# A change to a kernel

A Trainium2 kernel in raw Bass. Each change is traced through the code before it is run; then its result is given, and at the end why.

## The inputs

From the reference program:

~~~python
kernel_name = 'mk_seq_postln_d4_jaxref_r8_10c649'
~~~

The reference program's inputs, by name, type and shape:

~~~text
L0_attn_x: float32 [2, 512, 256]
L0_attn_wq: float32 [256, 256]
L0_attn_wk: float32 [256, 256]
L0_attn_wv: float32 [256, 256]
L0_attn_wu: float32 [256, 256]
L0_attn_wo: float32 [256, 256]
L0_ffn_Wg: float32 [8, 256, 256]
L0_ffn_Wu: float32 [8, 256, 256]
L0_ffn_Wd: float32 [8, 256, 256]
L0_ffn_Ga: float32 [2, 256, 64]
L0_ffn_Gb: float32 [2, 64, 256]
L0_ffn_Ua: float32 [2, 256, 64]
L0_ffn_Ub: float32 [2, 64, 256]
L0_ffn_Da: float32 [2, 256, 64]
L0_ffn_Db: float32 [2, 64, 256]
L0_ffn_Wr: float32 [256, 8]
L0_ffn_temperature: float32 [1]
L1_attn_w_q: float32 [256, 2048]
L1_attn_w_kv: float32 [256, 1024]
L1_attn_w_dense: float32 [2048, 256]
L1_ffn_wg: float32 [32, 256]
L1_ffn_w1: float32 [32, 256, 96]
L1_ffn_v1: float32 [32, 256, 96]
L1_ffn_w2: float32 [32, 96, 256]
L2_attn_W_kvD: float32 [64, 256]
L2_attn_W_qD: float32 [64, 256]
L2_attn_W_kU: float32 [128, 64]
L2_attn_W_vU: float32 [256, 64]
L2_attn_W_qU: float32 [128, 64]
L2_attn_W_rk: float32 [128, 256]
L2_attn_W_rq: float32 [128, 64]
L2_attn_W_o: float32 [256, 256]
L2_ffn_w_up_q: int32 [1024, 256]
L2_ffn_w_up_scale: float32 [1024, 4]
L2_ffn_b_up: float32 [1024]
L2_ffn_w_up_lora_a: float32 [256, 16]
L2_ffn_w_up_lora_b: float32 [16, 1024]
L2_ffn_w_down_q: int32 [256, 1024]
L2_ffn_w_down_scale: float32 [256, 16]
L2_ffn_b_down: float32 [256]
L2_ffn_w_down_lora_a: float32 [1024, 16]
L2_ffn_w_down_lora_b: float32 [16, 256]
L3_attn_Wq: float32 [256, 2048]
L3_attn_Wk: float32 [256, 2048]
L3_attn_Wv: float32 [256, 2048]
L3_attn_Wo: float32 [2048, 256]
L3_attn_lambda_q1: float32 [64]
L3_attn_lambda_k1: float32 [64]
L3_attn_lambda_q2: float32 [64]
L3_attn_lambda_k2: float32 [64]
L3_attn_gn_weight: float32 [2048]
L3_attn_gn_bias: float32 [2048]
L3_ffn_w1: float32 [704, 256]
L3_ffn_w2: float32 [704, 256]
L3_ffn_w3: float32 [256, 704]
~~~

## The kernel

This version passes the check below. Parts that the changes do not touch are left out, as marked.

~~~python
import math
from contextlib import ExitStack
import concourse.bass as bass
from concourse import mybir
P = 128
F32 = mybir.dt.float32
BF16 = mybir.dt.bfloat16
I32 = mybir.dt.int32
F32R = mybir.dt.float32r
ALU = mybir.AluOpType
ACT = mybir.ActivationFunctionType
AX = mybir.AxisListType
D = 256
NT = 8
T = NT * P
DC = D // P
BATCH = 2
SEQ = T // BATCH
HALF = 512
QT = SEQ // P
# ... lines 21 to 25 left out
class Steps:
    def __init__(self, sem, base=0):
        self.sem, self.base, self.n = sem, base, 0
    def add(self, instruction):
# ... lines 30 to 34 left out
    def do(self, eng, instruction):
        self.add(instruction)
        self.wait(eng)
# ... lines 38 to 51 left out
    def sb(self, name, shape, dt=F32):
        return self.stack.enter_context(self.nc.sbuf_tensor(f"{self.name}_{name}", shape, dt))
    def sem(self, name):
        return self.nc.alloc_semaphore(f"{self.name}_{name}")
def product3(nc, out, stationary, moving, start, stop):
    (s_hi, s_lo), (m_hi, m_lo) = stationary, moving
    nc.tensor.matmul(out, s_hi, m_hi, start=start, stop=False)
    nc.tensor.matmul(out, s_hi, m_lo, start=False, stop=False)
    return nc.tensor.matmul(out, s_lo, m_hi, start=False, stop=stop)
# ... lines 61 to 70 left out
def keep_busy(nc, env, bank, n):
    for _ in range(n):
        nc.tensor.matmul(bank, env.identb[:], env.blank[:], start=True, stop=True)
class Closing:
    def __init__(self, nc, env, name, st, out, whole, acc, acc_ready, first_bank=0):
        self.nc, self.env, self.out, self.whole, self.acc, self.acc_ready = nc, env, out, whole, acc, acc_ready
        self.bank = env.bank[first_bank:first_bank + 4]
# ... lines 78 to 82 left out
        self.added, self.summed, self.aggregated, self.rooted = (st.sem(n) for n in ("added", "summed", "aggregated", "rooted"))
        self.inverted, self.shifted, self.normed, self.normed_act = (st.sem(n) for n in ("inverted", "shifted", "normed", "normed_act"))
# ... lines 85 to 87 left out
    def vector(self, dve):
        nc, env, x_tok = self.nc, self.env, self.env.x_tok
        for half in range(2):
            for t in range(4 * half, 4 * half + 5):
                if t < 4 * half + 4:
                    self.acc_ready(dve, t)
                    nc.vector.tensor_tensor(x_tok[:, t, :], self.acc(t), x_tok[:, t, :], ALU.add).then_inc(self.added, 1)
                if t > 4 * half:
                    dve.wait_ge(self.added, t)
                    nc.vector.bn_stats(self.stats[:, t - 1, :], x_tok[:, t - 1, :]).then_inc(self.summed, 1)
            dve.wait_ge(self.summed, 4 * half + 4)
            for t in range(4 * half, 4 * half + 4):
                nc.vector.bn_aggr(self.moments[:, t, :], self.stats[:, t, :]).then_inc(self.aggregated, 1)
        for half in range(2):
            tiles = slice(4 * half, 4 * half + 4)
            dve.wait_ge(self.rooted, half + 1)
            nc.vector.reciprocal(self.rstd[:, tiles], self.deviation[:, tiles]).then_inc(self.inverted, 1)
            dve.wait_ge(self.inverted, half + 1)
            nc.vector.scalar_tensor_tensor(self.shift[:, tiles], self.moments[:, tiles, 0], -1.0, self.rstd[:, tiles], ALU.mult,
                                           ALU.mult).then_inc(self.shifted, 1)
            for t in range(4 * half, 4 * half + 2):
                nc.vector.tensor_scalar(x_tok[:, t, :], x_tok[:, t, :], self.moments[:, t, 0:1], self.rstd[:, t:t + 1],
                                        ALU.subtract, ALU.mult).then_inc(self.normed, 1)
        if self.out is None:
            for half in range(2):
                cols = slice(half * HALF, (half + 1) * HALF)
                if self.whole:
                    dve.wait_ge(self.transposed, 2 * half + 2)
                    nc.vector.tensor_copy(env.x_feat[:, 1, cols], self.bank[2 * half + 1]).then_inc(self.whole_copied, 1)
                for c in range(DC):
                    dve.wait_ge(self.high_copied, 2 * half + c + 1)
                    nc.vector.tensor_tensor(env.x_lo[:, c, cols], env.x_feat[:, c, cols] if self.whole else self.bank[2 * half + c],
                                            env.x_hi[:, c, cols].bitcast(F32), ALU.subtract).then_inc(self.low_made, 1)
    def scalar(self, act):
        nc, env, x_tok = self.nc, self.env, self.env.x_tok
        for half in range(2):
            tiles = slice(4 * half, 4 * half + 4)
            act.wait_ge(self.aggregated, 4 * half + 4)
            nc.scalar.activation(self.deviation[:, tiles], self.moments[:, tiles, 1], ACT.Sqrt, bias=env.eps[:]).then_inc(self.rooted, 1)
        for half in range(2):
            act.wait_ge(self.shifted, half + 1)
            for t in range(4 * half + 2, 4 * half + 4):
                nc.scalar.activation(x_tok[:, t, :], x_tok[:, t, :], ACT.Identity, scale=self.rstd[:, t:t + 1],
                                     bias=self.shift[:, t:t + 1]).then_inc(self.normed_act, 1)
        if self.out is None:
            for half in range(2):
                cols = slice(half * HALF, (half + 1) * HALF)
                if self.whole:
                    act.wait_ge(self.transposed, 2 * half + 1)
                    nc.scalar.activation(env.x_feat[:, 0, cols], self.bank[2 * half], ACT.Copy).then_inc(self.feat_copied, 1)
                    act.wait_ge(self.feat_copied, half + 1)
                for c in range(DC):
                    if not self.whole:
                        act.wait_ge(self.transposed, 2 * half + c + 1)
                    elif c == 1:
                        act.wait_ge(self.whole_copied, half + 1)
                    nc.scalar.activation(env.x_hi[:, c, cols], env.x_feat[:, c, cols] if self.whole else self.bank[2 * half + c],
                                         ACT.Copy).then_inc(self.high_copied, 1)
    def tensor(self, pe, waiting=True):
        if self.out is None:
            if waiting:
                pe.wait_ge(self.added, 2)
                keep_busy(self.nc, self.env, self.bank[0], 10)
            for half in range(2):
                pe.wait_ge(self.normed, 2 * half + 2)
                pe.wait_ge(self.normed_act, 2 * half + 2)
                for c in range(DC):
                    for i in range(4):
                        last = self.nc.tensor.transpose(self.bank[2 * half + c][:, i * P:(i + 1) * P],
                                                        self.env.x_tok[:, 4 * half + i, c * P:(c + 1) * P], self.env.ident[:])
                    last.then_inc(self.transposed, 1)
            if waiting:
                keep_busy(self.nc, self.env, self.env.bank[7], 8)
    def sync(self, sp):
        if self.out is not None:
            for half in range(2):
                sp.wait_ge(self.normed, 2 * half + 2)
                sp.wait_ge(self.normed_act, 2 * half + 2)
                sp.dma_start(self.out[half * HALF:(half + 1) * HALF, :].rearrange("(t p) d -> p t d", p=P),
                             self.env.x_tok[:, 4 * half:4 * half + 4, :]).then_inc(self.stored, 16)
            sp.wait_ge(self.stored, 32)
def finish_layer(nc, env, name, nk, hidden, w, out=None, exact_w=False, whole=True, nxt=None):
    bank = env.bank
    SLOTS = min(nk, 4)
    with Stage(nc, name) as st:
        h_hi, h_lo = (st.sb(f"h_{n}", [P, SLOTS, T], F32R) for n in ("hi", "lo"))
        if not exact_w:
            w_hi, w_lo = (st.sb(f"w_{n}", [P, SLOTS, D], F32R) for n in ("hi", "lo"))
        h_high, w_high, h_split, w_split, used = (st.sem(n) for n in ("h_high", "w_high", "h_split", "w_split", "used"))
        projected = st.sem("projected")
        close = Closing(nc, env, name, st, out, whole, lambda t: bank[t][:, 0:D], lambda eng, t: eng.wait_ge(projected, t + 1))
        half_cols = lambda half: slice(half * HALF, (half + 1) * HALF)
        block = st.stack.enter_context(nc.Block())
        def wait_slot(eng, k):
            if k >= SLOTS:
                eng.wait_ge(used, k - SLOTS + 1)
        @block.tensor
        def _(pe):
            def product(k, t):
                tok, slot, start, stop = slice(t * P, (t + 1) * P), k % SLOTS, k == 0, k == nk - 1
# ... lines 188 to 203 left out
            for t in range(NT):
# ... lines 205 to 208 left out
                mm.then_inc(projected, 1)
            close.tensor(pe)
        @block.gpsimd
        def _(pool):
            if not exact_w:
                for k in range(nk):
                    pool.wait_ge(w_high, k + 1)
                    wait_slot(pool, k)
                    nc.gpsimd.tensor_tensor(w_lo[:, k % SLOTS], w[:, k, :], w_hi[:, k % SLOTS].bitcast(F32),
                                            ALU.subtract).then_inc(w_split, 1)
        @block.vector
        def _(dve):
            for k in range(nk):
                wait_slot(dve, k)
                for half in range(2):
                    dve.wait_ge(h_high, 2 * k + half + 1)
                    nc.vector.tensor_tensor(h_lo[:, k % SLOTS, half_cols(half)], hidden[:, k, half_cols(half)],
                                            h_hi[:, k % SLOTS, half_cols(half)].bitcast(F32), ALU.subtract).then_inc(h_split, 1)
            close.vector(dve)
        @block.scalar
        def _(act):
            for k in range(nk):
# ... lines 231 to 233 left out
                for half in range(2):
                    nc.scalar.activation(h_hi[:, k % SLOTS, half_cols(half)], hidden[:, k, half_cols(half)], ACT.Copy).then_inc(h_high, 1)
# ... lines 236 to 245 left out
        self.nc, self.env, self.name = nc, env, name
# ... lines 247 to 253 left out
        self.sem = {n: nc.alloc_semaphore(f"{self.name}_{n}") for n in self.SEMS}
# ... lines 255 to 270 left out
        sp.dma_start(t["before"][:], src["const_before"]).then_inc(self.sem["small_loaded"], 16)
# ... lines 272 to 279 left out
class GroupedPrefetch(Prefetch):
    HPG, HD, GROUPS = 4, 128, 4
    SHAPES = {"wq_g": ([P, DC, HPG * HD], F32), "wk_g": ([P, DC, HD], F32), "wv_g": ([P, DC, HD], F32),
              "wq_hi": ([P, DC, HPG * HD], F32R), "wq_lo": ([P, DC, HPG * HD], F32R),
              "wk_hi": ([P, DC, HD], F32R), "wk_lo": ([P, DC, HD], F32R), "zeros": ([P, 1, 1], F32)}
    SEMS = ("w_loaded", "zeroed", "w_rounded", "w_split")
    def load(self, sp, g=0):
# ... lines 287 to 289 left out
        sp.dma_start(self.t["wq_g"][:], wq[:, :, bass.ts(g, self.HPG * self.HD)]).then_inc(loaded, 16)
        sp.dma_start(self.t["wk_g"][:], wkv[:, :, bass.ts(g, self.HD)]).then_inc(loaded, 16)
        sp.dma_start(self.t["wv_g"][:], wkv[:, :, self.GROUPS * self.HD:][:, :, bass.ts(g, self.HD)]).then_inc(loaded, 16)
    def split(self, pool, g=0):
# ... lines 294 to 298 left out
        for n in "kq":
            raw = t[f"w{n}_g"]
            nc.gpsimd.tensor_tensor(t[f"w{n}_hi"][:], raw[:], t["zeros"][:].to_broadcast([P, DC, raw.shape[2]]), ALU.add).then_inc(rounded, 1)
        for i, n in enumerate("kq"):
            pool.wait_ge(rounded, g * 2 + (i + 1))
            nc.gpsimd.tensor_tensor(t[f"w{n}_lo"][:], t[f"w{n}_g"][:], t[f"w{n}_hi"][:].bitcast(F32), ALU.subtract).then_inc(self.sem["w_split"], 1)
    def split_part(self, pool, g, i):
        nc, t, rounded = self.nc, self.t, self.sem["w_rounded"]
        n = "kq"[i % 2]
        raw, high, low = (t[f"w{n}_{part}"] for part in ("g", "hi", "lo"))
        if i == 0:
            pool.wait_ge(self.sem["w_loaded"], g * 48 + 48)
        if i < 2:
            nc.gpsimd.tensor_tensor(high[:], raw[:], t["zeros"][:].to_broadcast([P, DC, raw.shape[2]]), ALU.add).then_inc(rounded, 1)
        else:
            pool.wait_ge(rounded, g * 2 + (i - 1))
            nc.gpsimd.tensor_tensor(low[:], raw[:], high[:].bitcast(F32), ALU.subtract).then_inc(self.sem["w_split"], 1)
# ... lines 316 to 329 left out
class LatentPrefetch(Prefetch):
    L = 64
# ... lines 332 to 356 left out
class LatentContext(Prefetch):
    SHAPES = {"ctx": ([P, DC, T], F32), "wo_t": ([P, DC, D], F32)}
class DifferentialPrefetch(Prefetch):
    HD = 128
    SHAPES = {"w": ([P, 2, 3, DC, HD], F32), "w_hi": ([P, 2, 2, DC, HD], F32R), "w_lo": ([P, 2, 2, DC, HD], F32R),
              "zeros": ([P, 1, 1], F32)}
    SEMS = ("w_loaded0", "w_loaded1", "zeroed", "w_rounded", "w_split")
    def load_head(self, sp, h, slot):
        for j, n in enumerate("kqv"):
            sp.dma_start(self.t["w"][:, slot, j], self.env.src[f"L3_attn_W{n}"].rearrange("(c p) e -> p c e", p=P)[:, :, bass.ts(h, self.HD)]
# ... lines 367 to 370 left out
    def split_head(self, pool, head, slot, loaded):
# ... lines 372 to 374 left out
        nc.gpsimd.tensor_tensor(wide(t["w_hi"][:, slot]), wide(t["w"][:, slot, 0:2]), t["zeros"][:].to_broadcast([P, 2 * DC, self.HD]),
                                ALU.add).then_inc(self.sem["w_rounded"], 1)
        pool.wait_ge(self.sem["w_rounded"], head + 1)
        nc.gpsimd.tensor_tensor(t["w_lo"][:, slot], t["w"][:, slot, 0:2], t["w_hi"][:, slot].bitcast(F32),
                                ALU.subtract).then_inc(self.sem["w_split"], 1)
# ... lines 380 to 395 left out
            sp.dma_start(nat[0:LAST, HC - 1, :], w[(HC - 1) * P:H, :]).then_inc(loaded, 16)
        sp.dma_start(self.t["w3_nat"][:], self.env.src["L3_ffn_w3"].rearrange("(c p) h -> p c h", p=P)).then_inc(self.sem["w_loaded2"], 16)
def linear_attention(nc, env, pre, nxt):
    bank, x_tok, ident, src = env.bank, env.x_tok, env.ident, env.src
    HEADS, HD = 16, 16
    names = ["L0_attn_wq", "L0_attn_wk", "L0_attn_wv", "L0_attn_wu", "L0_attn_wo"]
# ... lines 402 to 415 stand in the diff
        causal_f32 = st.sb("causal_f32", [P, P])
        with ExitStack() as inner:
            sem = lambda n: nc.alloc_semaphore(f"linatt_{n}")
            x_loaded = sem("x_loaded")
# ... lines 420 to 426 stand in the diff
            q_read = sem("q_read")
            kv_made = sem("kv_made")
            kv_read = sem("kv_read")
            u_made = sem("u_made")
            u_read = sem("u_read")
# ... lines 432 to 446 stand in the diff
                sp.dma_start(x_tok[:], src["L0_attn_x"].rearrange("b (t p) d -> p (b t) d", p=P)).then_inc(x_loaded, 16)
                for i, n in enumerate(names):
# ... lines 449 to 454 stand in the diff
                pool.dma_start(causal_f32[:], src["const_causal"]).then_inc(const_loaded, 16)
                pool.dma_start(env.head_mask[:], src["const_head_mask"]).then_inc(const_loaded, 16)
                nc.gpsimd.memset(env.blank[:], 0.0)
                nc.gpsimd.memset(env.eps[:], LN_EPS).then_inc(const_made, 1)
# ... lines 459 to 464 stand in the diff
                pe.wait_ge(const_loaded, 48)
                pe.wait_ge(x_loaded, 16)
                job = 0
                for c in range(DC):
                    for half in range(2):
                        for i in range(4):
                            last = nc.tensor.transpose(bank[job % 4][:, i * P:(i + 1) * P],
                                                       x_tok[:, 4 * half + i, c * P:(c + 1) * P], ident[:])
                        last.then_inc(transposed, 1)
                        job += 1
                for c, first in w_jobs:
                    pe.wait_ge(w_loaded[first // 2], 32)
                    pe.wait_ge(t_low_made, job - 3)
                    for i in range(4):
                        w, e = first + i // 2, i % 2
                        last = nc.tensor.transpose(bank[job % 4][:, i * P:(i + 1) * P],
                                                   w_nat[:, w, e, c * P:(c + 1) * P], ident[:])
                    last.then_inc(transposed, 1)
                    job += 1
                pe.wait_ge(w_loaded[2], 16)
                pe.wait_ge(t_low_made, job - 3)
                for i in range(4):
                    last = nc.tensor.transpose(bank[job % 4][:, i * P:(i + 1) * P],
                                               w_nat[:, 4, i % 2, (i // 2) * P:(i // 2 + 1) * P], ident[:])
# ... lines 489 to 495 stand in the diff
                    m, half = j // 2, j % 2
                    if j >= 2:
                        pe.wait_ge(q_read, j - 1)
                    for c in range(DC):
                        last = product3(nc, bank[j % 2][:], w_parts(c, slice(m * P, (m + 1) * P)),
                                        x_parts(c, slice(half * HALF, (half + 1) * HALF)), start=c == 0, stop=c == 1)
                    last.then_inc(q_made, 1)
                for t in range(NT):
                    if t >= 2:
                        pe.wait_ge(kv_read, t - 1)
                        pe.wait_ge(u_read, t - 1)
                    for c in range(DC):
                        last = product3(nc, bank[2 + t % 2][:], x_parts(c, slice(t * P, (t + 1) * P)),
                                        w_parts(c, slice(D, 3 * D)), start=c == 0, stop=c == 1)
                    last.then_inc(kv_made, 1)
                    for c in range(DC):
                        last = product3(nc, bank[4 + t % 2][:, 0:D], x_parts(c, slice(t * P, (t + 1) * P)),
# ... lines 513 to 516 left out
                    for c in range(DC):
                        for i in range(QT):
                            t = b * QT + i
                            last = nc.tensor.matmul(bank[6][:, (2 * b + c) * P:(2 * b + c + 1) * P],
                                                    k_tok[:, t, c * P:(c + 1) * P], v_tok[:, t, c * P:(c + 1) * P],
                                                    start=i == 0, stop=i == QT - 1)
                last.then_inc(outer_made, 1)
# ... lines 524 to 542 stand in the diff
                for c in range(DC):
                    for half in range(2):
                        act.wait_ge(transposed, job + 1)
                        nc.scalar.activation(env.x_hi[:, c, half * HALF:(half + 1) * HALF], bank[job % 4][:],
                                             ACT.Copy).then_inc(t_copied_act, 1)
                        job += 1
                for c, first in w_jobs:
                    act.wait_ge(transposed, job + 1)
                    nc.scalar.activation(w_hi[:, c, first * D:(first + 2) * D], bank[job % 4][:],
# ... lines 552 to 559 stand in the diff
                    nc.scalar.activation(q_feat[:, m, half * HALF:(half + 1) * HALF], bank[j % 2][:], ACT.Relu,
                                         scale=0.25).then_inc(q_read, 1)
# ... lines 562 to 577 stand in the diff
                parts = [(env.x_hi, env.x_lo, c, slice(half * HALF, (half + 1) * HALF)) for c in range(DC) for half in range(2)]
                parts += [(w_hi, w_lo, c, slice(first * D, (first + 2) * D)) for c, first in w_jobs]
# ... lines 580 to 585 stand in the diff
                    nc.vector.tensor_copy(v_tok[:, t, :], bank[2 + t % 2][:, D:2 * D]).then_inc(kv_read, 1)
                dve.wait_ge(outer_made, 1)
                nc.vector.tensor_tensor(kv[:].rearrange("p b c e -> p (b c) e"),
# ... lines 589 to 617 stand in the diff
    steps.do(dve, nc.vector.tensor_copy(parts[:, :, :, 1], rest))
    steps.do(dve, nc.vector.tensor_tensor(rest, rest, parts[:, :, :, 1], ALU.subtract))
    nc.vector.tensor_copy(parts[:, :, :, 2], rest).then_inc(made, 1)
class GatedExperts:
    LAG = 3
    def __init__(self, nc, env, st, name, ch, groups, load_inc, wb_slots, scaled_slots, w_nat=None, w_loaded=None):
        self.nc, self.env, self.CH, self.K, self.groups, self.load_inc = nc, env, ch, 2 * ch, groups, load_inc
# ... lines 625 to 629 left out
        self.gate = st.sb("gate", [P, 2, HALF])
        self.scaled = st.sb("scaled", [P, scaled_slots, T])
        self.wb = st.sb("wb", [P, wb_slots, T])
        self.h_hi = st.sb("h_hi", [P, 2, T], F32R)
        self.h_lo = st.sb("h_lo", [P, 2, T], F32R)
        self.d_hi = st.sb("d_hi", [P, 2, D], F32R)
        self.d_lo = st.sb("d_lo", [P, 2, D], F32R)
        self.zeros = st.sb("zeros", [P, HALF], BF16)
# ... lines 638 to 642 left out
        self.gate_read, self.mult, self.weighted = st.sem("gate_read"), st.sem("mult"), st.sem("weighted")
        self.h_high, self.h_split, self.d_high, self.d_split = (st.sem(n) for n in ("h_high", "h_split", "d_high", "d_split"))
        self.used, self.acc_made = st.sem("used"), st.sem("acc_made")
        self.acc = lambda t: env.bank[4 + t // 2][:, t % 2 * D:(t % 2 + 1) * D]
        self.close = Closing(nc, env, name, st, None, True, self.acc, lambda eng, t: eng.wait_ge(self.acc_made, t // 2 + 1))
    def turns(self, eng, turn):
# ... lines 649 to 651 left out
        with eng.Fori(1, n - 1) as i:
# ... lines 653 to 660 left out
    def wait_weights(self, eng, i, q):
        slot = q // self.CH % 2
        eng.wait_ge(self.w_loaded[slot], i * self.load_inc + (q // self.K + 1) * self.load_inc)
# ... lines 664 to 669 left out
    def split_low(self, dve, k, i, q):
# ... lines 671 to 673 left out
        self.nc.vector.tensor_tensor(self.w_lo[:, q % 2], self.weights(q), self.w_hi[:, q % 2].bitcast(F32),
                                     ALU.subtract).then_inc(self.w_split, 1)
    def hidden_high(self, act, k, q):
# ... lines 677 to 679 left out
        self.nc.scalar.activation(self.h_hi[:, q % 2], self.scaled[:, q % self.scaled_slots], ACT.Copy).then_inc(self.h_high, 1)
# ... lines 681 to 684 left out
    def down_low(self, pool, k, q, down_w):
# ... lines 686 to 688 left out
        self.nc.gpsimd.tensor_tensor(self.d_lo[:, q % 2:q % 2 + 1], down_w(k), self.d_hi[:, q % 2:q % 2 + 1].bitcast(F32),
                                     ALU.subtract).then_inc(self.d_split, 1)
    def hidden_low(self, dve, k, q):
# ... lines 692 to 694 left out
        self.nc.vector.tensor_tensor(self.h_lo[:, q % 2], self.scaled[:, q % self.scaled_slots], self.h_hi[:, q % 2].bitcast(F32),
                                     ALU.subtract).then_inc(self.h_split, 1)
    def scalar_program(self, act, down_w, after):
        def turn(k, i, q, last):
            for half in range(2):
# ... lines 700 to 702 left out
                self.nc.scalar.activation(self.gate[:, half, :], self.env.bank[2 * half], ACT.Silu).then_inc(self.gate_read, 1)
# ... lines 704 to 715 left out
        self.close.scalar(act)
    def vector_program(self, dve, between, clear=True):
        def turn(k, i, q, last):
            for half in range(2):
# ... lines 720 to 723 left out
                self.nc.vector.tensor_tensor(self.scaled[:, q % self.scaled_slots, half * HALF:(half + 1) * HALF], self.gate[:, half, :],
# ... lines 725 to 753 left out
        nc, env = self.nc, self.env
# ... lines 755 to 797 left out
def golden_experts(nc, env, pre, nxt):
    bank, x_feat, ident, src = env.bank, env.x_feat, env.ident, env.src
# ... lines 800 to 804 left out
    with Stage(nc, "golden") as st:
        w_router, temperature, before, lora_a, lora_b = (pre.t[n] for n in ("w_router", "temperature", "before", "lora_a", "lora_b"))
# ... lines 807 to 812 left out
        b_hi, b_lo = (st.sb(f"b_{n}", [P, 3, NL, D], F32R) for n in ("hi", "lo"))
# ... lines 814 to 827 left out
        sem = lambda n: nc.alloc_semaphore(f"golden_{n}")
# ... lines 829 to 873 left out
        def _(pool):
# ... lines 875 to 878 left out
            nc.gpsimd.tensor_tensor(b_lo[:], lora_b[:], b_hi[:].bitcast(F32), ALU.subtract).then_inc(b_low, 1)
# ... lines 880 to 927 left out
        def _(act):
            act.wait_ge(vec, 1)
            act.wait_ge(logits_made, 1)
            nc.scalar.activation(inh[:].rearrange("p t e -> p (t e)"), bank[4][:, 0:NT * E], ACT.Sigmoid,
                                 scale=inv_temp[:]).then_inc(inhibited, 1)
# ... lines 933 to 1023 left out
def grouped_attention(nc, env, pre, nxt):
    bank, x_feat, src = env.bank, env.x_feat, env.src
    HEADS, GROUPS, HD = 16, 4, 128
    HPG = HEADS // GROUPS
# ... lines 1028 to 1030 left out
    with Stage(nc, "gqa") as st:
# ... lines 1032 to 1036 left out
        with Stage(nc, "gqa_att") as at:
            q_hi, q_lo = (at.sb(f"q_{n}", [P, HPG, T], F32R) for n in ("hi", "lo"))
            k_hi, k_lo = (at.sb(f"k_{n}", [P, T], F32R) for n in ("hi", "lo"))
            v_hi, v_lo = (at.sb(f"v_{n}", [P, NT, HD], F32R) for n in ("hi", "lo"))
            PACKED = QT * (QT + 1) // 2 * P
            probs = at.sb("probs", [P, 2, PACKED])
            pt_hi, pt_lo = (at.sb(f"pt_{n}", [P, PACKED], F32R) for n in ("hi", "lo"))
# ... lines 1044 to 1053 left out
            inverted, probs_ready = sem("inverted"), sem("probs_ready")
# ... lines 1055 to 1188 left out
            def _(dve):
# ... lines 1190 to 1199 left out
                def lower_projection(g, j):
                    kind, h, half = jobs[j]
                    cols, tiles = slice(half * HALF, (half + 1) * HALF), slice(4 * half, 4 * half + 4)
# ... lines 1203 to 1238 left out
def top8_experts(nc, env, pre, nxt):
    bank, x_feat, ident, src = env.bank, env.x_feat, env.ident, env.src
    E, F = 32, 96
    EG = 4
    GROUPS = E // EG
# ... lines 1244 to 1369 left out
def latent_attention(nc, env, pre, nxt):
    bank, x_feat, ident, src = env.bank, env.x_feat, env.ident, env.src
    HEADS, HD, L = 16, 16, 64
# ... lines 1373 to 1386 left out
    with Stage(nc, "mla") as st:
        wo_t, ctx = nxt.t["wo_t"], nxt.t["ctx"]
        with Stage(nc, "mla_att") as at:
# ... lines 1390 to 1394 left out
            table = at.sb("table", [P, 1])
# ... lines 1396 to 1398 left out
            parts = at.sb("parts", [P, 2, 2, 2, T], F32R)
# ... lines 1400 to 1419 left out
            ctx_made, ctx_read, inverted = at.sem("ctx_made"), at.sem("ctx_read"), at.sem("inverted")
# ... lines 1421 to 1424 left out
            half_cols = lambda half: slice(half * HALF, (half + 1) * HALF)
# ... lines 1426 to 1568 left out
            def _(act):
# ... lines 1570 to 1575 left out
                for half in range(2):
                    act.wait_ge(latent_made, half + 1)
                    nc.scalar.activation(latent[:, half * HALF:(half + 1) * HALF], bank[4 + half], ACT.Copy,
                                         scale=latent_scale[:]).then_inc(latent_read, 1)
# ... lines 1580 to 1615 left out
            def _(dve):
# ... lines 1617 to 1653 left out
                def invert(p, chunks):
                    if p:
                        dve.wait_ge(ctx_read, p)
                    dve.wait_ge(ctx_made, p + 1)
                    for i in chunks:
                        nc.vector.reciprocal(inv[:, i * P:(i + 1) * P], bank[6][:, i * P:(i + 1) * P]).then_inc(inverted, 1)
# ... lines 1660 to 1680 left out
def four_bit_ffn(nc, env, pre, nxt):
    bank, x_tok, ident, src = env.bank, env.x_tok, env.ident, env.src
# ... lines 1683 to 1685 left out
    ctx, wo_t = pre.t["ctx"], pre.t["wo_t"]
    with Stage(nc, "q4") as st:
        down_t = st.sb("down_t", [P, HC, D])
        hidden = st.sb("hidden", [P, HC, T])
        with Stage(nc, "q4_up") as up:
            ctx_hi, ctx_lo = (up.sb(f"ctx_{n}", [P, DC, T], F32R) for n in ("hi", "lo"))
            wo_hi, wo_lo = (up.sb(f"wo_{n}", [P, DC, D], F32R) for n in ("hi", "lo"))
            zeros = up.sb("zeros", [P, HALF], BF16)
            up_hi, up_lo = (up.sb(f"up_{n}", [P, DC, H], F32R) for n in ("hi", "lo"))
# ... lines 1695 to 1711 left out
            cleared, ctx_high, wo_high, ctx_split, wo_split, projected = (
# ... lines 1713 to 1716 left out
            acc = lambda t: bank[4 + t // 2][:, t % 2 * D:(t % 2 + 1) * D]
            close = Closing(nc, env, "fin4", up, None, False, acc, lambda eng, t: eng.wait_ge(projected, t // 2 + 1), first_bank=4)
# ... lines 1719 to 1754 left out
            def _(pe):
# ... lines 1756 to 1778 left out
                for t in range(NT):
                    tok = slice(t * P, (t + 1) * P)
# ... lines 1781 to 1874 left out
def differential_attention(nc, env, pre, nxt):
    bank, psum, x_feat, ident, src = env.bank, env.psum, env.x_feat, env.ident, env.src
    HEADS, DH = 16, 64
    HD = 2 * DH
    LAMBDA_INIT = 0.8
# ... lines 1880 to 1882 left out
    with Stage(nc, "diff") as st:
# ... lines 1884 to 1889 left out
        with Stage(nc, "diff_att") as at:
# ... lines 1891 to 1896 left out
            wv_hi, wv_lo = (at.sb(f"wv_{n}", [P, DC, 2 * HD], F32R) for n in ("hi", "lo"))
# ... lines 1898 to 1914 left out
            inverted, ratioed, mixed_made = sem("inverted"), sem("ratioed"), sem("mixed_made")
# ... lines 1916 to 2219 left out
        with Stage(nc, "diff_norm") as no:
            w_hi, w_lo = (no.sb(f"w_{n}", [P, HEADS, D], F32R) for n in ("hi", "lo"))
            h_hi, h_lo = (no.sb(f"h_{n}", [P, 2, T], F32R) for n in ("hi", "lo"))
# ... lines 2223 to 2225 left out
            shift_hi, shift_lo = (no.sb(f"shift_{n}", [P, D], F32R) for n in ("hi", "lo"))
# ... lines 2227 to 2231 left out
            table = no.sb("table", [P, 1])
            gn_made, gn_read, vec, rooted, normed = (no.sem(n) for n in ("gn_made", "gn_read", "vec", "spread_rooted", "head_normed"))
# ... lines 2234 to 2237 left out
            acc = lambda t: bank[4 + t // 2][:, t % 2 * D:(t % 2 + 1) * D]
            close = Closing(nc, env, "fin6", no, env.out if env.last == 7 else None, False, acc,
# ... lines 2240 to 2300 left out
            def _(pe):
# ... lines 2302 to 2307 left out
                def transposes(h):
                    pe.wait_ge(normed, h + 1)
                    for half in range(2):
                        n = 2 * h + half
                        if half:
                            pe.wait_ge(normed_act, h + 1)
                        if n >= 4:
                            pe.wait_ge(h_low, n - 3)
                        elif n == 3:
                            pe.wait_ge(gn_read, 1)
                        for k in range(4):
                            last = nc.tensor.transpose(bank[n % 4][:, k * P:(k + 1) * P], ctx_tok[:, 4 * half + k, h, :], ident[:])
                        last.then_inc(feat_made, 1)
                def product(h, t):
                    tok = slice(t * P, (t + 1) * P)
# ... lines 2323 to 2344 left out
            def _(act):
# ... lines 2346 to 2349 left out
                nc.scalar.activation(gn[:].rearrange("p i h -> p (i h)"), bank[3][:, 0:2 * HEADS], ACT.Copy,
                                     scale=1.0 - LAMBDA_INIT).then_inc(gn_read, 1)
# ... lines 2352 to 2354 left out
                def normalise(h):
                    for t in ACT_TILES:
                        n = h * NT + t
                        last = nc.scalar.activation(ctx_tok[:, t, h, :], ctx_tok[:, t, h, :], ACT.Identity,
                                                    scale=var[:, n:n + 1], bias=spread[:, n:n + 1])
# ... lines 2360 to 2385 left out
def ternary_ffn(nc, env, pre, nxt):
    bank, ident, src = env.bank, env.ident, env.src
# ... lines 2388 to 2391 left out
    with Stage(nc, "tern") as st:
# ... lines 2393 to 2397 left out
        gate = st.sb("gate", [P, 2, HALF])
# ... lines 2399 to 2402 left out
        with ExitStack() as inner:
            sem = lambda n: inner.enter_context(nc.semaphore(f"tern_{n}"))
            filled, cleared, summed, total_made, vec, quantised = (sem(n) for n in ("filled", "cleared", "summed", "total_made", "vec", "quantised"))
            w_made, w_read, summed_act = sem("w_made"), sem("w_read"), sem("summed_act")
            x1_made, x2_made, gated, multiplied = sem("x1_made"), sem("x2_made"), sem("gated"), sem("multiplied")
# ... lines 2408 to 2519 left out
def program(nc, src, out, last=8):
    env = Env()
    env.golden = (1.0 / math.e, 0.5 - math.log(4.0 / 3.0), 0.5)
    env.src, env.out, env.last = src, out.rearrange("b s d -> (b s) d"), last
    with ExitStack() as keep:
        sb = lambda n, shape, dt=F32: keep.enter_context(nc.sbuf_tensor(n, shape, dt))
        env.x_tok = sb("x_tok", [P, NT, D])
        env.x_feat = sb("x_feat", [P, DC, T])
        env.x_hi = sb("x_hi", [P, DC, T], F32R)
        env.x_lo = sb("x_lo", [P, DC, T], F32R)
        env.ident = sb("ident", [P, P])
        env.head_mask = sb("head_mask", [P, P])
        env.identb = sb("identb", [P, P], BF16)
        env.causal = sb("causal", [P, P], BF16)
        env.eps = sb("eps", [P, 1])
        env.blank = sb("blank", [P, HALF], BF16)
        env.psum = keep.enter_context(nc.psum_tensor("psum", [P, 8, 512], F32))
        env.bank = [env.psum[:, i, :] for i in range(8)]
# ... lines 2538 to 2572 left out
def kernel(**inputs):
# ... lines 2574 to 2578 left out
    for name, a in {**inputs, **constants()}.items():
        arrays[f"in_{name}"] = np.ascontiguousarray(a)
        src[name] = nc.dram_tensor(f"in_{name}", a.shape, mybir.dt.from_np(arrays[f"in_{name}"].dtype),
# ... lines 2582 to 2586 left out
~~~

## The check

Each version is built for the chip and then run in the instruction-level simulator with its race detector on. The run must end, and the outputs must be finite and agree with the reference within bounds. A version can fail by a data race, a semaphore race, a deadlock, NaN or inf, wrong values, a read of memory that it has not written, or a refusal by the build. The simulator fills memory that was never written with NaN and refuses most reads of bytes that still belong to an earlier tile.

## Change 1, to the kernel above

~~~diff
--- before.py
+++ after.py
@@ -402,14 +402,15 @@
     with Stage(nc, "linatt") as st:
         w_nat = st.sb("w_nat", [P, 5, DC, D])
         w_hi, w_lo = (st.sb(f"w_{n}", [P, DC, 4 * D], F32R) for n in ("hi", "lo"))
-        wo_t = st.sb("wo_t", [P, DC, D])
+        wo_hi, wo_lo = (st.sb(f"wo_{n}", [P, DC, D], F32R) for n in ("hi", "lo"))
         q_feat = st.sb("q_feat", [P, DC, T])
         k_tok = st.sb("k_tok", [P, NT, D])
         v_tok = st.sb("v_tok", [P, NT, D])
         u_tok = st.sb("u_tok", [P, NT, D])
         o_tok = st.sb("o_tok", [P, NT, D])
         o_sq = st.sb("o_sq", [P, NT, D])
-        o_feat = st.sb("o_feat", [P, DC, T])
+        o_hi, o_lo = (st.sb(f"o_{n}", [P, DC, T], F32R) for n in ("hi", "lo"))
+        table = st.sb("table", [P, 1])
         kv = st.sb("kv", [P, BATCH, DC, P])
         norm = st.sb("norm", [P, NT * HEADS])
         rnorm = st.sb("rnorm", [P, NT * HEADS])
@@ -420,7 +421,7 @@
             const_loaded = sem("const_loaded")
             const_made = sem("const_made")
             w_loaded = [sem(f"w_loaded{i}") for i in range(3)]
-            transposed = sem("transposed")
+            transposed = sem("head_transposed")
             t_copied_act = sem("t_copied_act")
             t_low_made = sem("t_low_made")
             q_made = sem("q_made")
@@ -432,15 +433,24 @@
             outer_made = sem("outer_made")
             outer_read = sem("outer_read")
             o_made = sem("o_made")
-            o_read = sem("o_read")
             squared = sem("squared")
-            summed = sem("summed")
-            rooted = sem("rooted")
+            summed = sem("head_summed")
+            rooted = sem("head_rooted")
             scaled = sem("scaled")
             gated = sem("gated")
             vec = sem("vec")
             o_transposed = sem("o_transposed")
-            o_copied = sem("o_copied")
+            o_high, o_low = sem("o_high"), sem("o_low")
+            inverted, u_scaled, projected = sem("head_inverted"), sem("u_scaled"), sem("projected")
+            acc = lambda t: bank[4 + t // 2][:, t % 2 * D:(t % 2 + 1) * D]
+            close = Closing(nc, env, "fin0", st, env.out if env.last == 1 else None, True, acc,
+                            lambda eng, t: eng.wait_ge(projected, t // 2 + 1))
+            o_pair = lambda b: bank[b]
+            o_of = lambda t: bank[t // 2][:, t % 2 * D:(t % 2 + 1) * D]
+            of_heads = lambda a: a.rearrange("p (h e) -> p h e", e=HD)
+            rnorm_of = lambda t: rnorm[:, t * HEADS:(t + 1) * HEADS].unsqueeze(2).to_broadcast([P, HEADS, HD])
+            half_norm = lambda half: slice(half * QT * HEADS, (half + 1) * QT * HEADS)
+            half_cols = lambda half: slice(half * HALF, (half + 1) * HALF)
             block = inner.enter_context(nc.Block())
             @block.sync
             def _(sp):
@@ -449,6 +459,7 @@
                     sp.dma_start(w_nat[:, i], src[n].rearrange("(c p) d -> p c d", p=P)).then_inc(w_loaded[i // 2], 16)
                 if nxt:
                     nxt.load(sp)
+                close.sync(sp)
             @block.gpsimd
             def _(pool):
                 pool.dma_start(env.ident[:], src["const_ident"]).then_inc(const_loaded, 16)
@@ -459,6 +470,11 @@
                 pool.wait_ge(const_loaded, 48)
                 nc.gpsimd.tensor_copy(env.identb[:], env.ident[:]).then_inc(const_made, 1)
                 nc.gpsimd.tensor_copy(env.causal[:], causal_f32[:]).then_inc(const_made, 1)
+                pool.wait_ge(u_read, NT)
+                for half in range(2):
+                    pool.wait_ge(inverted, half + 1)
+                    for t in range(4 * half + 1, 4 * half + 4):
+                        nc.gpsimd.tensor_tensor(of_heads(u_tok[:, t, :]), of_heads(u_tok[:, t, :]), rnorm_of(t), ALU.mult).then_inc(u_scaled, 1)
             w_jobs = [(c, 2 * pair) for pair in range(2) for c in range(DC)]
             @block.tensor
             def _(pe):
@@ -489,7 +505,7 @@
                 last.then_inc(transposed, 1)
                 job += 1
                 pe.wait_ge(t_copied_act, job)
-                pe.wait_ge(t_low_made, job - 1)
+                pe.wait_ge(t_low_made, job)
                 x_parts = lambda c, cols: (env.x_hi[:, c, cols], env.x_lo[:, c, cols])
                 w_parts = lambda c, cols: (w_hi[:, c, cols], w_lo[:, c, cols])
                 for j in range(4):
@@ -524,19 +540,38 @@
                 pe.wait_ge(outer_read, 1)
                 pe.wait_ge(q_read, 4)
                 for t in range(NT):
-                    if t >= 2:
-                        pe.wait_ge(o_read, t - 1)
                     for c in range(DC):
-                        last = nc.tensor.matmul(bank[t % 2][:, c * P:(c + 1) * P], q_feat[:, c, t * P:(t + 1) * P],
+                        last = nc.tensor.matmul(o_of(t)[:, c * P:(c + 1) * P], q_feat[:, c, t * P:(t + 1) * P],
                                                 kv[:, t // QT, c, :], start=True, stop=True)
-                    last.then_inc(o_made, 1)
-                for j in range(4):
-                    half, c = j // 2, j % 2
+                    if t % 2:
+                        last.then_inc(o_made, 1)
+                pe.wait_ge(u_read, NT)
+                pe.wait_ge(const_made, 2)
+                keep_busy(nc, env, bank[7], 10)
+                for b in range(4, 8):
+                    nc.tensor.matmul(bank[b], env.identb[:], env.blank[:], start=True, stop=False)
+                def transposes(half):
                     pe.wait_ge(gated, 4 * half + 4)
-                    for i in range(4):
-                        last = nc.tensor.transpose(bank[2 + j][:, i * P:(i + 1) * P],
-                                                   o_tok[:, 4 * half + i, c * P:(c + 1) * P], ident[:])
-                    last.then_inc(o_transposed, 1)
+                    for c in range(DC):
+                        for i in range(4):
+                            last = nc.tensor.transpose(bank[2 * half + c][:, i * P:(i + 1) * P],
+                                                       o_tok[:, 4 * half + i, c * P:(c + 1) * P], ident[:])
+                        last.then_inc(o_transposed, 1)
+                def products(tiles):
+                    pe.wait_ge(o_low, 2 * (tiles[0] // 4) + 2)
+                    for t in tiles:
+                        tok = slice(t * P, (t + 1) * P)
+                        for c in range(DC):
+                            last = product3(nc, acc(t), (o_hi[:, c, tok], o_lo[:, c, tok]), (wo_hi[:, c], wo_lo[:, c]), start=False,
+                                            stop=t % 2 == 1 and c == DC - 1)
+                        if t % 2:
+                            last.then_inc(projected, 1)
+                transposes(0)
+                products((0, 1))
+                transposes(1)
+                products((2, 3))
+                products((4, 5, 6, 7))
+                close.tensor(pe)
             @block.scalar
             def _(act):
                 job = 0
@@ -552,8 +587,7 @@
                                          ACT.Copy).then_inc(t_copied_act, 1)
                     job += 1
                 act.wait_ge(transposed, job + 1)
-                nc.scalar.activation(wo_t[:], bank[job % 4][:].rearrange("p (c e) -> p c e", c=DC),
-                                     ACT.Copy).then_inc(t_copied_act, 1)
+                nc.scalar.activation(wo_hi[:].rearrange("p c e -> p (c e)"), bank[job % 4][:], ACT.Copy).then_inc(t_copied_act, 1)
                 for j in range(4):
                     m, half = j // 2, j % 2
                     act.wait_ge(q_made, j + 1)
@@ -562,16 +596,24 @@
                 for t in range(NT):
                     act.wait_ge(u_made, t + 1)
                     nc.scalar.activation(u_tok[:, t, :], bank[4 + t % 2][:, 0:D], ACT.Silu).then_inc(u_read, 1)
-                for t in range(NT):
-                    act.wait_ge(o_read, t + 1)
-                    nc.scalar.activation(o_sq[:, t, :], o_tok[:, t, :], ACT.Square).then_inc(squared, 1)
-                act.wait_ge(summed, NT)
-                nc.scalar.activation(norm[:], norm[:], ACT.Sqrt, scale=1.0 / HD).then_inc(rooted, 1)
-                for j in range(4):
-                    half, c = j // 2, j % 2
-                    act.wait_ge(o_transposed, j + 1)
-                    nc.scalar.activation(o_feat[:, c, half * HALF:(half + 1) * HALF], bank[2 + j][:],
-                                         ACT.Copy).then_inc(o_copied, 1)
+                act.wait_ge(const_made, 1)
+                nc.scalar.activation(table[:], env.eps[:], ACT.Sqrt)
+                def square(b):
+                    act.wait_ge(o_made, b + 1)
+                    nc.scalar.activation(o_sq[:, 2 * b:2 * b + 2, :].rearrange("p t d -> p (t d)"), o_pair(b), ACT.Square).then_inc(squared, 1)
+                def root(half):
+                    act.wait_ge(summed, 2 * half + 2)
+                    nc.scalar.activation(norm[:, half_norm(half)], norm[:, half_norm(half)], ACT.Sqrt, scale=1.0 / HD).then_inc(rooted, 1)
+                for b in range(3):
+                    square(b)
+                root(0)
+                square(3)
+                root(1)
+                for half in range(2):
+                    for c in range(DC):
+                        act.wait_ge(o_transposed, 2 * half + c + 1)
+                        nc.scalar.activation(o_hi[:, c, half_cols(half)], bank[2 * half + c], ACT.Copy).then_inc(o_high, 1)
+                close.scalar(act)
             @block.vector
             def _(dve):
                 dve.wait_ge(const_made, 1)
@@ -580,6 +622,10 @@
                 for job, (hi, lo, c, cols) in enumerate(parts):
                     dve.wait_ge(t_copied_act, job + 1)
                     nc.vector.tensor_tensor(lo[:, c, cols], bank[job % 4], hi[:, c, cols].bitcast(F32), ALU.subtract).then_inc(t_low_made, 1)
+                job = len(parts)
+                dve.wait_ge(t_copied_act, job + 1)
+                nc.vector.tensor_tensor(wo_lo[:].rearrange("p c e -> p (c e)"), bank[job % 4],
+                                        wo_hi[:].bitcast(F32).rearrange("p c e -> p (c e)"), ALU.subtract).then_inc(t_low_made, 1)
                 for t in range(NT):
                     dve.wait_ge(kv_made, t + 1)
                     nc.vector.tensor_scalar(k_tok[:, t, :], bank[2 + t % 2][:, 0:D], 0.0, 0.25, ALU.max, ALU.mult)
@@ -589,29 +635,45 @@
                                         bank[6][:].rearrange("p (g e) -> p g e", g=4),
                                         env.head_mask[:].unsqueeze(1).to_broadcast([P, 4, P]),
                                         ALU.mult).then_inc(outer_read, 1)
-                for t in range(NT + 1):
-                    if t < NT:
-                        dve.wait_ge(o_made, t + 1)
-                        nc.vector.tensor_copy(o_tok[:, t, :], bank[t % 2][:, 0:D]).then_inc(o_read, 1)
-                    if t > 0:
-                        dve.wait_ge(squared, t)
-                        nc.vector.tensor_reduce(norm[:, (t - 1) * HEADS:t * HEADS],
-                                                o_sq[:, t - 1, :].rearrange("p (h e) -> p h e", e=HD), AX.X,
-                                                ALU.add).then_inc(summed, 1)
+                def sums(b):
+                    dve.wait_ge(squared, b + 1)
+                    nc.vector.tensor_reduce(norm[:, b * 2 * HEADS:(b + 1) * 2 * HEADS],
+                                            o_sq[:, 2 * b:2 * b + 2, :].rearrange("p t (h e) -> p (t h) e", e=HD), AX.X,
+                                            ALU.add).then_inc(summed, 1)
                 steps = Steps(vec)
-                dve.wait_ge(rooted, 1)
-                steps.do(dve, nc.vector.tensor_scalar(norm[:], norm[:], 1e-12, None, ALU.max))
-                steps.do(dve, nc.vector.reciprocal(rnorm[:], norm[:]))
+                def invert(half):
+                    dve.wait_ge(rooted, half + 1)
+                    steps.do(dve, nc.vector.tensor_scalar(norm[:, half_norm(half)], norm[:, half_norm(half)], 1e-12, None, ALU.max))
+                    nc.vector.reciprocal(rnorm[:, half_norm(half)], norm[:, half_norm(half)]).then_inc(inverted, 1)
+                def gate_first(half):
+                    t = 4 * half
+                    dve.wait_ge(inverted, half + 1)
+                    nc.vector.tensor_tensor(of_heads(o_tok[:, t, :]), of_heads(o_of(t)), rnorm_of(t), ALU.mult).then_inc(scaled, 1)
+                    dve.wait_ge(scaled, half + 1)
+                    nc.vector.tensor_tensor(o_tok[:, t, :], o_tok[:, t, :], u_tok[:, t, :], ALU.mult).then_inc(gated, 1)
+                def gate(t):
+                    dve.wait_ge(u_scaled, t // 4 * 3 + t % 4)
+                    nc.vector.tensor_tensor(o_tok[:, t, :], o_of(t), u_tok[:, t, :], ALU.mult).then_inc(gated, 1)
+                def lower(half):
+                    for c in range(DC):
+                        dve.wait_ge(o_high, 2 * half + c + 1)
+                        nc.vector.tensor_tensor(o_lo[:, c, half_cols(half)], bank[2 * half + c], o_hi[:, c, half_cols(half)].bitcast(F32),
+                                                ALU.subtract).then_inc(o_low, 1)
+                for b in range(3):
+                    sums(b)
+                invert(0)
+                sums(3)
                 dve.wait_ge(u_read, NT)
-                for t in range(NT + 1):
-                    if t < NT:
-                        heads = o_tok[:, t, :].rearrange("p (h e) -> p h e", e=HD)
-                        nc.vector.tensor_tensor(heads, heads, rnorm[:, t * HEADS:(t + 1) * HEADS].unsqueeze(2).to_broadcast([P, HEADS, HD]),
-                                                ALU.mult).then_inc(scaled, 1)
-                    if t > 0:
-                        dve.wait_ge(scaled, t)
-                        nc.vector.tensor_tensor(o_tok[:, t - 1, :], o_tok[:, t - 1, :], u_tok[:, t - 1, :], ALU.mult).then_inc(gated, 1)
-        finish_layer(nc, env, "fin0", DC, o_feat, wo_t, out=env.out if env.last == 1 else None)
+                gate_first(0)
+                for t in (1, 2, 3):
+                    gate(t)
+                invert(1)
+                gate_first(1)
+                lower(0)
+                for t in (5, 6, 7):
+                    gate(t)
+                lower(1)
+                close.vector(dve)
 def split_in_three(steps, dve, nc, parts, value, rest, made):
     steps.do(dve, nc.vector.tensor_copy(parts[:, :, :, 0], value))
     steps.do(dve, nc.vector.tensor_tensor(rest, value, parts[:, :, :, 0], ALU.subtract))
~~~

### Trace

1. The hunks, in order.
 - Buffers: `wo_t` becomes `wo_hi`, `wo_lo` (F32R [P,2,256]); `o_feat` becomes `o_hi`, `o_lo` (F32R [P,2,1024]); `table` [P,1] is new.
 - Semaphore strings: "transposed", "summed" and "rooted" gain the prefix "head_"; `o_read` and `o_copied` go; `o_high`, `o_low`, `inverted`, `u_scaled` and `projected` come.
 - `close = Closing(..., st, ...)` now lives in the linatt stage, with `acc` in banks 4 to 7.
 - sync: `close.sync`. gpsimd: six in-place scalings of `u_tok`.
 - tensor: the `t_low_made` wait goes from 8 to 9; o products go to banks 0 to 3; banks 4 to 7 are zeroed; transposes, products and `close.tensor` follow.
 - scalar: `wo_hi`, a Sqrt on `eps`, squares from PSUM, roots per half, `o_hi`, close.
 - vector: `wo_lo`, sums per pair, `invert`, gates, `lower`, close. `finish_layer` is removed.

2. Names. Do the new stage-mates collide? `Closing` makes "added", "summed", "aggregated", "rooted", "inverted", "shifted", "normed", "normed_act" through `st.sem`, so they become "linatt_summed" and so on. The local ones are "linatt_head_summed", "linatt_head_rooted", "linatt_head_inverted" and "linatt_head_transposed". The remaining `Closing` names are left out, but `transposed` is the one renamed here. No visible clash.

3. Space. `wo` grows by 2 KiB and `o` by 8 KiB. The nested stage that vanishes held `h_hi`, `h_lo` (2 slots × 4 KiB × 2 = 16 KiB) and `w_hi`, `w_lo` (4 KiB) on top of linatt. The peak falls, and the semaphore count falls too.

4. Head transposes. Jobs 0 to 3 are x, 4 to 7 are w, and job 8 is wo in bank 0. Before job 8 the PE waits `t_low_made` 5, which is vector job 4, the previous bank 0 reader. ACT writes `wo_hi` after `transposed` 9 and raises `t_copied_act` to 9. Vector has `len(parts)` = 8, waits 9, reads bank 0 and `wo_hi`, and raises `t_low_made` to 9. Could the q product j=0 overwrite bank 0 early? The PE waits `t_low_made` 9 and `t_copied_act` 9, so both reads have ended. The two flattened views are both [P,512] with the column order of the old `wo_t` view.

5. The o products. t=0,1 use bank 0, t=2,3 bank 1, t=6,7 bank 3. Banks 0 and 1 were last read by ACT for q, closed by `q_read` 4. Banks 2 and 3 were read by vector for k and v before `outer_read` on the same in-order queue, and the PE waits `outer_read` 1. Each matmul has start and stop set and accumulates nothing, so clearing the bank's bits does no harm; the Trainium skill's PSUM page says only bits are cleared, not data. `o_made` rises only at odd t, so when ACT reads bank b the PE is already beyond it.

6. Zeroing. Banks 4 and 5 were read by ACT for u, closed by `u_read` 8; bank 6 is closed by `outer_read`; bank 7 had no reader. Who wrote `env.blank` and `env.identb`? Pool order is memset blank, memset eps (1), copy identb (2), copy causal (3). `pe.wait_ge(const_made, 2)` covers identb directly. The blank memset carries no increment, yet each Pool core takes its instructions in order, and eps completes only when all eight cores have finished, so blank is finished too. The zero matmul with start=True sets all 512 columns' bits, and the later start=False products then add to 0 in both halves of the bank. No second start occurs in banks 4 to 7 until the closing `keep_busy`.

7. Squares and sums. `square(0..2)`, `root(0)`, `square(3)`, `root(1)` on ACT; `sums(0..2)`, `invert(0)`, `sums(3)` on vector. `sums(b)` writes norm columns 32b to 32b+31; half 0 is 0 to 63, that is b=0,1, and `root(0)` waits `summed` 2. `root(1)` waits 4, reached after `sums(3)`, which waits `squared` 4, issued after `root(0)`. Could `sums(2)` collide with `root(0)`? It writes 64 to 95, disjoint. `invert` waits `rooted`, then its `steps.do` orders the clamp before the reciprocal.

8. Scaling and gating. Pool waits `u_read` 8 and `inverted` 1, scales tiles 1, 2, 3 (`u_scaled` 1 to 3), then after `inverted` 2 tiles 5, 6, 7 (4 to 6). `gate` waits `t // 4 * 3 + t % 4`: t=1 gives 1, t=3 gives 3, t=5 gives 4, t=7 gives 6. Tiles 0 and 4 are left unscaled in `u_tok`; `gate_first` multiplies by rnorm, waits `scaled` 1 or 2, then multiplies by u, which `u_read` 8 covers. The value o·rnorm·u matches the old one everywhere. The Pool operands are all SBUF, and each vector operation has at most one PSUM input.

9. Overwriting o. `transposes(0)` writes banks 0 and 1, which held o of tiles 0 to 3. Are all readers finished? `gated` 4 ends vector's reads; ACT's squares precede them through `squared`, `summed`, `rooted`, `inverted`. `transposes(1)` waits `gated` 8 before banks 2 and 3. Meanwhile vector's tile 4 reads bank 2 while the PE writes 0 and 1, so no bank is shared. ACT and vector both read the transposed bank: `lower` waits `o_high` 2·half+c+1, so ACT has moved to the next bank.

10. Cycles. PE `transposes(0)` needs `gated` 4, which needs only `invert(0)` and Pool. `products((0, 1))` needs `o_low` 2, after `invert(1)`, `gate_first(1)` and `lower(0)`; `lower(0)` needs `o_high` 2, and ACT needs `o_transposed` 2, already given. Tiles 5 to 7 wait only on Pool; then `transposes(1)`, ACT, `lower(1)`, `o_low` 4 and the last products. ACT's `root(1)` needs `sums(3)`, which vector reaches before its gates. No cycle.

11. Closing. `projected` rises to 1 after t=1, 2 after t=3, 3 and 4 after t=5 and 7; `acc_ready` waits t//2+1. So vector reads a bank only when both halves are complete, while the PE is in a later one. `keep_busy` on bank 0 waits `added` 2, and vector adds only after `lower(1)`, so reads of banks 0 to 3 have ended. `x_tok` is loaded long before, ordered through `transposed`, `t_copied_act`. `x_hi` and `x_lo` are rewritten after the head's PE reads. `env.eps` is covered by ACT's `const_made` 1. `table` is written and never read.

12. Weighing. The riskiest new access is the transposes' overwrite of banks 0 to 3 while o still sits there, closed by `pe.wait_ge(gated, 4 * half + 4)` and the chain behind it. The second is the reading of `blank`, closed by Pool order before `const_made` 2. No fault remains on the printed lines; the forecast is a pass, with small doubt over the omitted `Closing` names.

Verdict before the run: it passes the check (chance of passing: 88 in 100).

### Result

The version passed the check. It also gave the right result on a Trainium2 chip.

## Why change 1 passed

A near version failed with a data race:

~~~text
RaceCondition: Single-core race (core 0)
READ(identb) without proper synchronization with prior op WRITE(identb) which is Pool instruction #10, but this READ is only synchronized with Pool instructions through #9.
Prior Instruction I-85 :  PL TensorCopy wait:S[linatt_const_loaded]>=48 out=[dt.bfloat16@identb_set:[[128, 128], [1, 128]]] in=[dt.float32@ident_set:[[128, 128], [1, 128]]]  update:S[linatt_const_made]++1
[cut]
~~~

From that version to this one:

~~~diff
--- before.py
+++ after.py
@@ -547,4 +547,5 @@
                         last.then_inc(o_made, 1)
                 pe.wait_ge(u_read, NT)
+                pe.wait_ge(const_made, 2)
                 keep_busy(nc, env, bank[7], 10)
                 for b in range(4, 8):
~~~

The riskiest spot is a small read. In the tensor program `keep_busy(nc, env, bank[7], 10)` and the four zeroing matmuls read `env.identb` and `env.blank`. Pool writes `blank`, then `eps` (`const_made` 1), then `identb` (`const_made` 2), then `causal`.

The line `pe.wait_ge(const_made, 2)` puts the PE behind the `identb` copy. In order, only that copy can supply the second increment.

The near version lacks just that line. Its message names Pool TensorCopy I-85, `out=[dt.bfloat16@identb_set...]`, as instruction #10, and says the read was synchronized only through #9. The unnamed reader is likely the first `keep_busy` matmul.

The order through #9 likely came by way of the vector's `dve.wait_ge(const_made, 1)`, whose later work the PE does wait for. That would cover `blank` and `eps` but not `identb`. `const_loaded` at 48 covers only the three constant DMAs, among them that of `ident`, which is the copy's input. `pe.wait_ge(u_read, NT)` says nothing of Pool's `identb` copy.

The deciding rule is stated by the message: a read must be ordered after the last write of its bytes. The skill page says the engines run in parallel and synchronize only through semaphores. What the missing wait would do on a chip: not run.

The trace in hindsight. The forecast was right. Step 6 decided it: it asked who wrote `env.blank` and `env.identb`, recounted `const_made` as eps 1, identb 2, causal 3, and closed on `pe.wait_ge(const_made, 2)`, the line the near version lacks.

One sentence is too narrow: step 10 says that `gated` 4 needs only `invert(0)` and Pool, but on the vector queue `sums(3)` and the wait for `u_read` also stand before the gates. The step names `sums(3)` later, and no cycle comes of it. 

Step 12 ranked the bank overwrite first and named `blank` second. The near run shows `identb` as the read that this wait protects.

Step 2 rested on left-out lines for the other `Closing` names, and step 3 for the sizes of the `Closing` buffers. The pass settles the names and the space for the build and the simulator.

To carry over. When a change moves in an early matmul that reads constants made on Pool, find the increment that follows each constant's own write and check that the PE is ordered behind that count, by its own wait or by way of another engine; an earlier count of the same semaphore covers only the earlier constants.
